# Thinning the cross-engine semaphore waits in the edge-max phase and the edge-hidden phase, with one reordering of TensorE stages

A Trainium2 kernel in raw Bass, reviewed for correctness before it was run.

## The reference

~~~python
import numpy as np
import jax
import jax.numpy as jnp
def _softmax(x, axis=-1):
    return jax.nn.softmax(x, axis=axis)
def _gelu(x):
    return jax.nn.gelu(x, approximate=True)
def _silu(x):
    return jax.nn.silu(x)
def _sigmoid(x):
    return jax.nn.sigmoid(x)
def _layernorm(x, axis=-1, eps=1e-05):
    m = jnp.mean(x, axis=axis, keepdims=True)
    v = jnp.var(x, axis=axis, keepdims=True)
    return (x - m) / jnp.sqrt(v + eps)
def _scatter_add(tgt, idx, src, axis=0):
    return tgt.at[idx].add(src)
def _segment_sum(src, seg, n):
    return jax.ops.segment_sum(src, seg, n)
kernel_name = 'mk_gnn_preln_d2_gnn_r8_f61d4e'
def setup_inputs(seed: int=0):
    np.random.seed(seed)
    _w = jnp.asarray
    def _rec_inputs():
        import jax
        import jax.numpy as jnp
        _gk = jax.random.key(seed)
        x = -0.000202 + 1 * jax.random.normal(jax.random.fold_in(_gk, 1), (12500, 64), jnp.float32)
        _s = jax.random.randint(jax.random.fold_in(_gk, 2), (100000,), 0, 12500, jnp.int32)
        _d = jax.random.randint(jax.random.fold_in(_gk, 3), (100000,), 0, 12500, jnp.int32)
        _loop = jnp.arange(12500, dtype=jnp.int32)
        src = jnp.concatenate([_s, _d, _loop])
        dst = jnp.concatenate([_d, _s, _loop])
        _o = jnp.argsort(dst, stable=True)
        src = src[_o]
        dst = dst[_o]
        edge_attr_64 = 0.000189758 + 1.00013 * jax.random.normal(jax.random.fold_in(_gk, 12), (212500, 64), jnp.float32)
        return (x, src, dst, edge_attr_64)
    x, src, dst, edge_attr_64 = _rec_inputs()
    def _L0_gnn_setup():
        import jax, jax.numpy as jnp
        import numpy as np
        N_NODES = 12500
        N_EDGES = 200000
        IN_CH = 64
        OUT_CH = 64
        key = jax.random.key(seed)
        ks = jax.random.split(key, 6)
        x = jax.random.normal(ks[0], (N_NODES, IN_CH), dtype=jnp.float32)
        edge_index = jax.random.randint(ks[1], (2, N_EDGES), 0, N_NODES, dtype=jnp.int64)
        W1 = jax.random.normal(ks[2], (2 * IN_CH, OUT_CH), dtype=jnp.float32) * (1.0 / np.sqrt(2 * IN_CH))
        b1 = jnp.zeros((OUT_CH,), dtype=jnp.float32)
        W2 = jax.random.normal(ks[3], (OUT_CH, OUT_CH), dtype=jnp.float32) * (1.0 / np.sqrt(OUT_CH))
        b2 = jnp.zeros((OUT_CH,), dtype=jnp.float32)
        return {'x': x, 'edge_index': edge_index, 'W1': W1, 'b1': b1, 'W2': W2, 'b2': b2}
    _L0_gnn_all = _L0_gnn_setup()
    _L0_gnn_in = {k: v for k, v in _L0_gnn_all.items() if k in ('W1', 'b1', 'W2', 'b2')}
    del _L0_gnn_all
    def _L1_gnn_setup():
        import jax, jax.numpy as jnp
        import numpy as np
        EPS = 1e-05
        def _bn(h, gamma, beta):
            mu = h.mean(axis=0)
            var = ((h - mu) ** 2).mean(axis=0)
            return (h - mu) * jax.lax.rsqrt(var + EPS) * gamma + beta
        def _mlp(h, W1, b1, g1, be1, W2, b2):
            h = h @ W1 + b1
            h = jax.nn.relu(_bn(h, g1, be1))
            return h @ W2 + b2
        key = jax.random.key(seed)
        ks = jax.random.split(key, 12)
        N, E = (6250, 100000)
        node_dim, edge_dim, hidden = (64, 64, 128)
        d_in1 = node_dim + edge_dim
        d_in2 = node_dim + hidden
        def lin(k, fi, fo):
            s = 1.0 / np.sqrt(fi)
            return jax.random.uniform(k, (fi, fo), jnp.float32, -s, s)
        inp = {'x': jax.random.normal(ks[0], (N, node_dim), jnp.float32), 'edge_index': jax.random.randint(ks[1], (2, E), 0, N, jnp.int32), 'edge_attr': jax.random.normal(ks[2], (E, edge_dim), jnp.float32), 'u': jax.random.normal(ks[3], (1, 16), jnp.float32), 'batch': jnp.zeros((N,), jnp.int32), 'W1a': lin(ks[4], d_in1, hidden), 'b1a': jnp.zeros((hidden,), jnp.float32), 'g1a': jnp.ones((hidden,), jnp.float32), 'be1a': jnp.zeros((hidden,), jnp.float32), 'W2a': lin(ks[5], hidden, hidden), 'b2a': jnp.zeros((hidden,), jnp.float32), 'W1b': lin(ks[6], d_in2, hidden), 'b1b': jnp.zeros((hidden,), jnp.float32), 'g1b': jnp.ones((hidden,), jnp.float32), 'be1b': jnp.zeros((hidden,), jnp.float32), 'W2b': lin(ks[7], hidden, node_dim), 'b2b': jnp.zeros((node_dim,), jnp.float32)}
        return inp
    _L1_gnn_all = _L1_gnn_setup()
    _L1_gnn_in = {k: v for k, v in _L1_gnn_all.items() if k in ('u', 'W1a', 'b1a', 'g1a', 'be1a', 'W2a', 'b2a', 'W1b', 'b1b', 'g1b', 'be1b', 'W2b', 'b2b')}
    del _L1_gnn_all
    return {'x': x, 'src': src, 'dst': dst, 'edge_attr_64': edge_attr_64, 'L0_gnn_W1': _L0_gnn_in['W1'], 'L0_gnn_b1': _L0_gnn_in['b1'], 'L0_gnn_W2': _L0_gnn_in['W2'], 'L0_gnn_b2': _L0_gnn_in['b2'], 'L1_gnn_u': _L1_gnn_in['u'], 'L1_gnn_W1a': _L1_gnn_in['W1a'], 'L1_gnn_b1a': _L1_gnn_in['b1a'], 'L1_gnn_g1a': _L1_gnn_in['g1a'], 'L1_gnn_be1a': _L1_gnn_in['be1a'], 'L1_gnn_W2a': _L1_gnn_in['W2a'], 'L1_gnn_b2a': _L1_gnn_in['b2a'], 'L1_gnn_W1b': _L1_gnn_in['W1b'], 'L1_gnn_b1b': _L1_gnn_in['b1b'], 'L1_gnn_g1b': _L1_gnn_in['g1b'], 'L1_gnn_be1b': _L1_gnn_in['be1b'], 'L1_gnn_W2b': _L1_gnn_in['W2b'], 'L1_gnn_b2b': _L1_gnn_in['b2b']}
def reference(x, src, dst, edge_attr_64, L0_gnn_W1, L0_gnn_b1, L0_gnn_W2, L0_gnn_b2, L1_gnn_u, L1_gnn_W1a, L1_gnn_b1a, L1_gnn_g1a, L1_gnn_be1a, L1_gnn_W2a, L1_gnn_b2a, L1_gnn_W1b, L1_gnn_b1b, L1_gnn_g1b, L1_gnn_be1b, L1_gnn_W2b, L1_gnn_b2b):
    import jax
    import jax.numpy as jnp
    def _L0_gnn_ref(x, edge_index, W1, b1, W2, b2):
        import jax, jax.numpy as jnp
        import numpy as np
        N_NODES = 12500
        N_EDGES = 200000
        IN_CH = 64
        OUT_CH = 64
        src = edge_index[0]
        dst = edge_index[1]
        x_i = x[dst]
        x_j = x[src]
        edge_features = jnp.concatenate([x_i, x_j - x_i], axis=-1)
        h = jax.nn.relu(edge_features @ W1 + b1)
        edge_messages = h @ W2 + b2
        out = jax.ops.segment_max(edge_messages, dst, num_segments=x.shape[0])
        return jnp.where(jnp.isfinite(out), out, jnp.zeros_like(out))
    def _L1_gnn_ref(x, edge_index, edge_attr, u, batch, W1a, b1a, g1a, be1a, W2a, b2a, W1b, b1b, g1b, be1b, W2b, b2b):
        import jax, jax.numpy as jnp
        import numpy as np
        EPS = 1e-05
        def _bn(h, gamma, beta):
            mu = h.mean(axis=0)
            var = ((h - mu) ** 2).mean(axis=0)
            return (h - mu) * jax.lax.rsqrt(var + EPS) * gamma + beta
        def _mlp(h, W1, b1, g1, be1, W2, b2):
            h = h @ W1 + b1
            h = jax.nn.relu(_bn(h, g1, be1))
            return h @ W2 + b2
        row, col = (edge_index[0], edge_index[1])
        out = jnp.concatenate([x[row], edge_attr], axis=1)
        out = _mlp(out, W1a, b1a, g1a, be1a, W2a, b2a)
        out = jax.ops.segment_sum(out, col, num_segments=x.shape[0])
        out = jnp.concatenate([x, out], axis=1)
        return _mlp(out, W1b, b1b, g1b, be1b, W2b, b2b)
    edge_index = jnp.stack([src, dst])
    batch0 = jnp.zeros((12500,), jnp.int32)
    h = jnp.maximum(_layernorm(x, axis=-1), 0.0)
    x = x + _L0_gnn_ref(h, edge_index, L0_gnn_W1, L0_gnn_b1, L0_gnn_W2, L0_gnn_b2)
    h = jnp.maximum(_layernorm(x, axis=-1), 0.0)
    x = x + _L1_gnn_ref(h, edge_index, edge_attr_64, L1_gnn_u, batch0, L1_gnn_W1a, L1_gnn_b1a, L1_gnn_g1a, L1_gnn_be1a, L1_gnn_W2a, L1_gnn_b2a, L1_gnn_W1b, L1_gnn_b1b, L1_gnn_g1b, L1_gnn_be1b, L1_gnn_W2b, L1_gnn_b2b)
    return x
_drawn_inputs = setup_inputs
def setup_inputs(seed=0):
    import zlib
    import numpy as np
    out = dict(_drawn_inputs(seed))
    spreads = {'L0_gnn_b1': (0.0, 0.1),
     'L0_gnn_b2': (0.0, 0.1),
     'L1_gnn_b1a': (0.0, 0.8),
     'L1_gnn_g1a': (1.0, 0.2),
     'L1_gnn_be1a': (0.0, 0.288),
     'L1_gnn_b2a': (0.0, 0.1),
     'L1_gnn_b1b': (0.0, 0.8),
     'L1_gnn_g1b': (1.0, 0.2),
     'L1_gnn_be1b': (0.0, 0.1),
     'L1_gnn_b2b': (0.0, 0.1)}
    factors = {}
    for name, (base, spread) in spreads.items():
        noise = np.random.default_rng([zlib.crc32(name.encode()), seed]).standard_normal(out[name].shape)
        drawn = base * np.exp(spread * noise) if base else spread * noise
        out[name] = jnp.asarray(drawn.astype(out[name].dtype))
    for name, factor in factors.items():
        out[name] = (out[name] * factor).astype(out[name].dtype)
    return out
~~~

## The kernel before

This version passed the check below.

Parts that the change does not touch are left out, as marked.

~~~python
from contextlib import ExitStack
import concourse.bass as bass
from concourse import mybir
P = 128
ALU = mybir.AluOpType
ACT = mybir.ActivationFunctionType
AX = mybir.AxisListType
F32 = mybir.dt.float32
BF16 = mybir.dt.bfloat16
I32 = mybir.dt.int32
I16 = mybir.dt.int16
BIG = 1.0e38
EPS = 1e-5
def at_least(eng, semaphore, value):
    if isinstance(value, int) and value <= 0:
        return
    eng.wait_ge(semaphore, value)
def at_least_apart(eng, semaphore, value, passed):
    at_least(eng, semaphore, value)
    if not isinstance(value, int):
        eng.sem_inc(passed, 1)
class Chain:
# ... lines 23 to 42 left out
def gnn_kernel(nc, x, src, dst, edge_attr, W1, b1, W2, b2, W1a, b1a, g1a, be1a, W2a, b2a,
               W1b, b1b, g1b, be1b, W2b, b2b, out):
    N, C = x.shape
    E = src.shape[0]
    HID = W1a.shape[1]
    assert C == 64 and HID == 128
    J = 4
    BLK = P * J
    STEP = 2 * BLK
    CHUNK_BITS = (4 * BLK).bit_length() - 1
    assert 4 * BLK == 1 << CHUNK_BITS
    CO = 2048
    NCO = -(-E // CO)
    EP = NCO * CO
    NBLK = EP // BLK
    HB = NBLK // 2
    MID = HB * BLK
    GRP = 256
    NGRP = EP // GRP
    PAD_DST = 2 ** 15 - 1
    NI = 100
    FULL_NI = N // P
    REST = N - FULL_NI * P
    NP = P * NI
    NODE_EVERY = 4
    NI_PAD = NBLK // NODE_EVERY
    assert NI <= NI_PAD
    assert FULL_NI < NI <= 128 and REST > 0 and NBLK % 8 == 0 and HB % 4 == 0
    FULL_CO = E // CO
    LAST_BLK = E // BLK
    TAIL = E - LAST_BLK * BLK
    assert LAST_BLK == NBLK - 1 and TAIL % J == 0 and TAIL > 0
    NB = 10
    NSTEP = NI // NB
    NS = 5
    SSTEP = NI // NS
    SLOTS = 4
    OUT_OF_RANGE = 1.0e6
    assert 3 * P < NBLK <= 4 * P and N < PAD_DST and NGRP <= 1024
    def dram(name, shape, dt=F32):
        return nc.dram_tensor(name, shape, dt, kind="Internal").ap()
# ... lines 84 to 91 left out
    CHUNK = 4 * BLK
# ... lines 93 to 96 left out
    with stack:
        def tensor(scope, name, shape, dt=F32):
            return scope.enter_context(nc.sbuf_tensor(name, shape, dt))
        def banks(scope, name, shape, dt=F32):
            return scope.enter_context(nc.psum_tensor(name, shape, dt))
        def sem(name):
            phase_sems.append(nc.alloc_semaphore(name))
# ... lines 104 to 123 left out
        src_at = NI_PAD * (C + 1)
        src_cols = node_sums[:, src_at:src_at + NBLK * J].bitcast(I32).rearrange("p (k j) -> p k j", j=J)
        spare_at = src_at + NBLK * J
        assert NI * P >= 2 * NI * C and NI * HID >= spare_at + 4 * BLK + CO + NI
        def norm_step(chain, k, stats, small, var_made, dev_made, made, result):
# ... lines 129 to 147 left out
        NORM_LINKS = NB + 7
# ... lines 149 to 156 left out
        with ExitStack() as s1:
# ... lines 158 to 205 left out
            HALF_CO = CO // GRP // 2
# ... lines 207 to 225 left out
            FILLS = EP * C // (P * CO)
            PIECE_BITS = (P * CO // C).bit_length() - 1
# ... lines 228 to 315 left out
            def _(pe):
# ... lines 317 to 327 left out
                pe.wait_ge(w_made, 1)
                def turn(r, s):
                    k = r * 2 + s
                    at_least(pe, normed_made, NB * (k + 1))
# ... lines 332 to 334 left out
                    mm.then_inc(normed_turned, 1)
                def product(r, s):
                    k = r * 2 + s
                    at_least(pe, normed_copied, k + 1)
# ... lines 339 to 343 left out
                    mm.then_inc(ab_made, 1)
                pipeline(pe, NSTEP, 2, [(0, turn), (0, product)])
                pe.wait_ge(start_made, SSTEP)
                pe.wait_ge(last_padded, 1)
# ... lines 348 to 350 left out
                for g in range(4):
                    rows = min(P, NBLK - g * P)
                    pe.wait_ge(src_f_made, g + 1)
                    at_least(pe, src_made, g)
# ... lines 355 to 358 left out
            def _(act):
# ... lines 360 to 365 left out
                for g in range(4):
                    rows = min(P, LAST_BLK - g * P)
                    act.dma_start(src_rows[0:rows, g, :],
                                  src[g * P * BLK:(g * P + rows) * BLK].rearrange("(p c) -> p c", c=BLK)).then_inc(src_in, 16)
                act.dma_start(src_rows[LAST_BLK - 3 * P:NBLK - 3 * P, 3, 0:TAIL],
                              src[LAST_BLK * BLK:E].rearrange("(p c) -> p c", p=1)).then_inc(src_in, 16)
                act.wait_ge(firsts_ready, 2)
# ... lines 373 to 407 left out
            def _(dve):
# ... lines 409 to 518 left out
                for g in range(4):
                    rows = min(P, NBLK - g * P)
                    dve.wait_ge(src_turned, g + 1)
                    nc.vector.tensor_copy(src_cols[:, g * P:g * P + rows, :],
                                          ps_src[:, :, 0:rows].rearrange("p j b -> p b j")).then_inc(src_made, 1)
        end_phase()
        with ExitStack() as s2:
            U = 4
# ... lines 527 to 542 left out
            gathered = [sem(f"gathered{i}") for i in range(U)]
            stored = [sem(f"stored{i}") for i in range(U)]
            (recv_turned, mask_spread, mask_copied, send_turned, fill_done, join_done, hidden_done, msg_done, max_done,
             back_turned, rows_made, w2_clear, w2_in) = (
                sem(n) for n in ("recv_turned", "mask_spread", "mask_copied", "send_turned", "fill_done", "join_done",
                                     "hidden_done", "msg_done", "max_done", "back_turned", "rows_made", "w2_clear", "w2_in"))
            fill_start = sem("fill_start")
            pool_passed, dve_passed = sem("pool_passed2"), sem("dve_passed2")
            block = s2.enter_context(nc.Block())
            @block.sync
            def _(sp):
                recv_v = recv_edges.rearrange("(k p j t) c -> p k (j t c)", p=P, j=J, t=2)
                max_v = max_edges.rearrange("(k p j t) c -> p k (j t c)", p=P, j=J, t=2)
                mask_v = same_max.rearrange("(t k c) -> t k c", t=2, k=HB)
                sp.wait_ge(w2_clear, 1)
                for h in range(2):
                    sp.dma_start(w2_twice[h * C:(h + 1) * C, h * C:(h + 1) * C], W2).then_inc(w2_in, 16)
                def load(r, s):
                    k = r * U + s
                    at_least(sp, recv_turned, k - U + 1)
                    sp.dma_start(recv_in[:, s, :, :].rearrange("p j c -> p (j c)"), recv_v[:, bass.ds(k, 1), :].rearrange("p a f -> p (a f)")).then_inc(loaded[s], 16)
                    at_least(sp, mask_spread, k - U + 1)
                    sp.dma_start(mask_in[:, s, :], mask_v[:, bass.ds(k, 1), :].rearrange("t a c -> t (a c)")).then_inc(loaded[s], 16)
                def store(r, s):
                    k = r * U + s
                    at_least(sp, rows_made, k + 1)
                    sp.dma_start(max_v[:, bass.ds(k, 1), :].rearrange("p a f -> p (a f)"), max_rows[:, s, :]).then_inc(stored[s], 16)
                pipeline(sp, HB, U, [(0, load), (3, store)])
                for s in range(U):
                    sp.wait_ge(stored[s], 16 * (HB // U))
            @block.gpsimd
            def _(pool):
                nc.gpsimd.memset(w2_twice[:, :], 0.0).then_inc(w2_clear, 1)
                def gather(r, s):
                    k = r * U + s
                    at_least_apart(pool, send_turned, k - U + 1, pool_passed)
                    for t in range(2):
                        for j in range(J):
                            pool.indirect_dma_start(out=send_in[:, s, j, t, :], out_offset=None, in_=send_table,
                                                    in_offset=bass.IndirectOffsetOnAxis(ap=src_cols[:, t * HB + k, j:j + 1], axis=0)
                                                    ).then_inc(gathered[s], 16)
                pipeline(pool, HB, U, [(0, gather)])
            @block.tensor
            def _(pe):
                def message(r, s):
                    k = r * U + s
                    at_least(pe, hidden_done, k + 1)
                    at_least(pe, max_done, k)
                    nc.tensor.matmul(ps_msg[:, :], w2_twice[:, :], hidden[:, s % 2, :], start=True, stop=True).then_inc(msg_done, 1)
                def turn_back(r, s):
                    k = r * U + s
                    at_least(pe, max_done, k + 1)
                    at_least(pe, rows_made, k - 1)
                    for j in range(J):
                        mm = nc.tensor.transpose(ps_back[s % 2][:, j, :], maxima[:, s % 2, j::J], ident[:, :])
                    mm.then_inc(back_turned, 1)
                def turn_in(r, s):
                    k = r * U + s
                    at_least(pe, loaded[s], 32 * (r + 1))
                    at_least(pe, fill_done, k - 1)
                    for j in range(J):
                        mm = nc.tensor.transpose(ps_recv[s % 2][:, j::J], recv_in[:, s, j, :], ident[:, :])
                    mm.then_inc(recv_turned, 1)
                    at_least(pe, mask_copied, k)
                    nc.tensor.matmul(ps_mask[:, :], sel2[:, :], mask_in[:, s, :], start=True, stop=True).then_inc(mask_spread, 1)
                    at_least(pe, gathered[s], 16 * 2 * J * (r + 1))
                    at_least(pe, join_done, k - 1)
                    for j in range(J):
                        mm = nc.tensor.transpose(ps_send[s % 2][:, j::J], send_in[:, s, j, :, :].rearrange("p t c -> p (t c)"), ident[:, :])
                    mm.then_inc(send_turned, 1)
                pe.wait_ge(w2_in, 32)
                pipeline(pe, HB, U, [(1, message), (2, turn_back), (0, turn_in)])
            @block.scalar
            def _(act):
                def copy_mask(r, s):
                    k = r * U + s
                    at_least(act, mask_spread, k + 1)
                    at_least(act, max_done, k - 1)
                    nc.scalar.copy(mask[:, s % 2, :], ps_mask[:, :]).then_inc(mask_copied, 1)
                def rows_out(r, s):
                    k = r * U + s
                    at_least(act, back_turned, k + 1)
                    at_least(act, stored[s], 16 * r)
                    nc.scalar.copy(max_rows[:, s, :], ps_back[s % 2][:, :, :].rearrange("p j q -> p (j q)")).then_inc(rows_made, 1)
                def relu(r, s):
                    k = r * U + s
                    at_least(act, join_done, k + 1)
                    at_least(act, msg_done, k - 1)
                    nc.scalar.activation(hidden[:, s % 2, :], joined[:, s % 2, :], ACT.Relu).then_inc(hidden_done, 1)
                pipeline(act, HB, U, [(2, copy_mask), (4, rows_out), (2, relu)])
            @block.vector
            def _(dve):
                nc.vector.memset(filled[:, 1, BLK - 1:BLK], -BIG).then_inc(fill_start, 1)
                nc.vector.memset(maxima[:, 1, BLK - 1:BLK], -BIG).then_inc(fill_start, 1)
                dve.wait_ge(fill_start, 2)
                def maximum(r, s):
                    k = r * U + s
                    at_least(dve, msg_done, k + 1)
                    at_least(dve, back_turned, k - 1)
                    at_least(dve, max_done, k)
                    nc.vector.tensor_tensor_scan(maxima[:, s % 2, :], mask[:, s % 2, :], ps_msg[:, :],
                                                 maxima[:, 1 - s % 2, BLK - 1:BLK], ALU.min, ALU.max).then_inc(max_done, 1)
                def fill(r, s):
                    k = r * U + s
                    at_least(dve, recv_turned, k + 1)
                    at_least(dve, mask_copied, k + 1)
                    at_least(dve, fill_done, k)
                    nc.vector.tensor_tensor_scan(filled[:, s % 2, :], mask[:, s % 2, :], ps_recv[s % 2][:, :],
                                                 filled[:, 1 - s % 2, BLK - 1:BLK], ALU.min, ALU.max).then_inc(fill_done, 1)
                def join(r, s):
                    k = r * U + s
                    at_least(dve, send_turned, k + 1)
                    at_least(dve, fill_done, k + 1)
                    at_least(dve, hidden_done, k - 1)
                    nc.vector.tensor_tensor(joined[:, s % 2, :], filled[:, s % 2, :], ps_send[s % 2][:, :], ALU.add).then_inc(join_done, 1)
                pipeline(dve, HB, U, [(1, maximum), (0, fill), (0, join)])
        end_phase()
        with ExitStack() as s3:
            max_in = tensor(s3, "max_in", [P, 2, NB, C])
            node_idx = tensor(s3, "node_idx", [P, 2, NB], I32)
            mid_max = tensor(s3, "mid_max", [P, C])
            b2_all = tensor(s3, "b2_all", [P, C])
            with_mid = tensor(s3, "with_mid", [P, NB, C])
            stats = tensor(s3, "stats3", [P, NB, 6])
            small = tensor(s3, "small3", [P, 8, NB])
            normed = tensor(s3, "normed3", [P, 2, NB, C])
            table_rows = tensor(s3, "table_rows", [P, 2, NB, C])
            max_got = [sem(f"max_got{i}") for i in range(2)]
            table_out = [sem(f"table_out{i}") for i in range(2)]
            idx_copied, mid_in, max_used, var_made, dev_made, normed_made, relu_made, kept = (
                sem(n) for n in ("idx_copied3", "mid_in3", "max_used", "var_made3", "dev_made3", "normed_made3", "relu_made3", "kept"))
            pool_passed, dve_passed = sem("pool_passed3"), sem("dve_passed3")
            block = s3.enter_context(nc.Block())
            @block.sync
            def _(sp):
                table_v = norm_table.rearrange("(i p) c -> p i c", p=P)
                sp.dma_start(mid_max[:, :], max_edges[2 * (MID - 1):2 * MID - 1, :].rearrange("a c -> (a c)").partition_broadcast(P)).then_inc(mid_in, 16)
                sp.dma_start(b2_all[:, :], b2.partition_broadcast(P)).then_inc(mid_in, 16)
                def store(r, s):
                    k = r * 2 + s
                    at_least(sp, relu_made, k + 1)
                    sp.dma_start(table_v[:, bass.ds(k * NB, NB), :], table_rows[:, s, :, :]).then_inc(table_out[s], 16)
                pipeline(sp, NSTEP, 2, [(0, store)])
                for s in range(2):
                    sp.wait_ge(table_out[s], 16 * (NSTEP // 2))
            @block.gpsimd
            def _(pool):
                def gather(r, s):
                    k = r * 2 + s
                    at_least(pool, max_got[s], 16 * NB * r)
                    nc.gpsimd.tensor_copy(node_idx[:, s, :], end_row[:, bass.ds(k * NB, NB)]).then_inc(idx_copied, 1)
                    at_least(pool, idx_copied, k + 1)
                    at_least_apart(pool, max_used, k - 1, pool_passed)
                    for i in range(NB):
                        pool.indirect_dma_start(out=max_in[:, s, i, :], out_offset=None, in_=max_edges,
# ... lines 698 to 738 left out
        with ExitStack() as s4:
            U = 8
            H = U // 2
# ... lines 742 to 744 left out
            hid = tensor(s4, "hid", [P, U // 4, 4, BLK])
            stats = tensor(s4, "stats4", [P, NBLK, 6])
            w1a = tensor(s4, "w1a", [P, HID])
            vec = tensor(s4, "vec4", [P, 3])
# ... lines 749 to 761 left out
            ps_node_h = banks(s4, "ps_node_h", [P, P])
            cleared, prep_in, w_turned, w_copied, w_multiplied, w_ready, node_taken, node_turned, node_copied, node_multiplied, node_made = (
                sem(n + "4") for n in ("cleared", "prep_in", "w_turned", "w_copied", "w_multiplied", "w_ready", "node_taken", "node_turned", "node_copied",
                                       "node_multiplied", "node_made"))
            loaded = [sem(f"loaded4_{i}") for i in range(U)]
            gathered = [sem(f"gathered4_{i}") for i in range(U)]
            stored = [sem(f"stored4_{i}") for i in range(U // 4)]
            w_in, turned, copied, multiplied, hid_made, stats_made, root_ready, root_made = (
                sem(n + "4") for n in ("w_in", "turned", "copied", "multiplied", "hid_made", "stats_made", "root_ready", "root_made"))
            edge_copied = sem("edge_copied")
            pool_passed, dve_passed = sem("pool_passed4"), sem("dve_passed4")
            block = s4.enter_context(nc.Block())
            @block.sync
            def _(sp):
# ... lines 776 to 779 left out
                    for n, v in enumerate((b1a, g1a, be1a)):
                        sp.dma_start(vec[:, n:n + 1], v.rearrange("(p a) -> p a", a=1)).then_inc(w_in, 16)
                sp.dma_start(w2a[:, :], W2a).then_inc(prep_in, 16)
                sp.dma_start(w1b_low[:, :], W1b[C:C + HID, :]).then_inc(prep_in, 16)
                sp.wait_ge(cleared, 2)
                sp.dma_start(w1b_top[0:C, :], W1b[0:C, :]).then_inc(prep_in, 16)
                with nc.allow_non_contiguous_dma(reason="one element per partition"):
                    sp.dma_start(b2a_col[:, C:C + 1], b2a.rearrange("(p a) -> p a", a=1)).then_inc(prep_in, 16)
                    sp.dma_start(b1b_col[:, :], b1b.rearrange("(p a) -> p a", a=1)).then_inc(prep_in, 16)
                def load(r, s):
                    k = r * U + s
                    at_least(sp, edge_copied, k - U + 1)
                    if isinstance(k, int) and k == LAST_BLK:
                        sp.dma_start(edge_in[0:TAIL // J, s, :, :].rearrange("p j c -> p (j c)"), edge_attr[LAST_BLK * BLK:E, :].rearrange("(p j) c -> p (j c)", j=J)).then_inc(loaded[s], 16)
                    else:
                        sp.dma_start(edge_in[:, s, :, :].rearrange("p j c -> p (j c)"), attr_v[:, bass.ds(k, 1), :].rearrange("p a f -> p (a f)")).then_inc(loaded[s], 16)
                def store(r, s):
                    if s % 4 != 3:
                        return
                    at_least(sp, hid_made, r * U + s + 1)
                    sp.dma_start(hid_v[:, bass.ds(r * (U // 4) + s // 4, 1), :].rearrange("p a f -> p (a f)"),
                                 hid[:, s // 4, :, :].rearrange("p b q -> p (b q)")).then_inc(stored[s // 4], 16)
                pipeline(sp, NBLK, U, [(0, load), (5, store)])
                for q in range(U // 4):
                    sp.wait_ge(stored[q], 16 * (NBLK // U))
            @block.gpsimd
            def _(pool):
                def gather(r, s):
                    k = r * U + s
                    at_least_apart(pool, turned, k - U + 1, pool_passed)
                    for j in range(J):
                        pool.indirect_dma_start(out=pairs[:, s, j, 0:C], out_offset=None, in_=norm_table,
                                                in_offset=bass.IndirectOffsetOnAxis(ap=src_cols[:, k, j:j + 1], axis=0)
                                                ).then_inc(gathered[s], 16)
                pipeline(pool, NBLK, U, [(0, gather)])
            @block.tensor
            def _(pe):
                def turn(r, s):
                    k = r * U + s
                    at_least(pe, edge_copied, k + 1)
                    at_least(pe, gathered[s], 16 * J * (r + 1))
                    at_least(pe, copied, k - 1)
                    for j in range(J):
                        mm = nc.tensor.transpose(ps_pairs[s % 2][:, j::J], pairs[:, s, j, :], ident[:, :])
                    mm.then_inc(turned, 1)
                def product(r, s):
                    k = r * U + s
                    at_least(pe, copied, k + 1)
                    at_least(pe, hid_made, k - 1)
                    nc.tensor.matmul(ps_hid[s % 2][:, :], w1a[:, :], pairs_t[:, s % 2, :], start=True, stop=True).then_inc(multiplied, 1)
                def turn_node(r, s):
                    if s % NODE_EVERY:
                        return
                    i, q = r * (U // NODE_EVERY) + s // NODE_EVERY, s // NODE_EVERY
                    at_least(pe, node_taken, i + 1)
                    at_least(pe, node_copied, i)
                    nc.tensor.transpose(ps_node_t[0:C + 1, :], node_in[:, q, :], ident[:, :]).then_inc(node_turned, 1)
                def product_node(r, s):
                    if s % NODE_EVERY:
                        return
                    i, q = r * (U // NODE_EVERY) + s // NODE_EVERY, s // NODE_EVERY
                    at_least(pe, node_copied, i + 1)
                    if not (isinstance(i, int) and i > NI):
                        at_least(pe, node_made, i)
                    nc.tensor.matmul(ps_node_h[:, :], w_norm[:, :], node_t[:, q, :], start=True, stop=True).then_inc(node_multiplied, 1)
                pe.wait_ge(prep_in, 16 * 5)
                nc.tensor.transpose(ps_node_t[:, :], w2a[:, :], ident[:, :]).then_inc(w_turned, 1)
                pe.wait_ge(w_copied, 1)
                nc.tensor.matmul(ps_node_h[:, :], w2a_t[:, :], w1b_low[:, :], start=True, stop=True).then_inc(w_multiplied, 1)
                nc.tensor.matmul(ps_node_t[0:C + 1, :], b2a_col[:, :], w1b_low[:, :], start=True, stop=True).then_inc(w_multiplied, 1)
                pe.wait_ge(w_ready, 2)
                pe.wait_ge(w_in, 64)
                pipeline(pe, NBLK, U, [(0, turn), (1, product), (0, turn_node), (NODE_EVERY, product_node)])
            @block.scalar
            def _(act):
                def copy(r, s):
                    k = r * U + s
                    at_least(act, turned, k + 1)
                    at_least(act, multiplied, k - 1)
                    nc.scalar.copy(pairs_t[:, s % 2, :], ps_pairs[s % 2][:, :]).then_inc(copied, 1)
                def copy_edge(r, s):
                    k = r * U + s
                    at_least(act, loaded[s], 16 * (r + 1))
                    at_least(act, turned, k - U + 1)
                    nc.scalar.copy(pairs[:, s, :, C:2 * C], edge_in[:, s, :, :]).then_inc(edge_copied, 1)
                def take_node(r, s):
                    if s % NODE_EVERY:
                        return
                    i, q = r * (U // NODE_EVERY) + s // NODE_EVERY, s // NODE_EVERY
                    at_least(act, node_turned, i - 1)
                    nc.scalar.copy(node_in[:, q, :], norm_deg[:, bass.ds(i, 1), :].rearrange("p a c -> p (a c)")).then_inc(node_taken, 1)
                def copy_node(r, s):
                    if s % NODE_EVERY:
                        return
                    i, q = r * (U // NODE_EVERY) + s // NODE_EVERY, s // NODE_EVERY
                    at_least(act, node_turned, i + 1)
                    at_least(act, node_multiplied, i - 1)
                    nc.scalar.copy(node_t[:, q, :], ps_node_t[0:C + 1, :]).then_inc(node_copied, 1)
                def bias_node(r, s):
                    if s % NODE_EVERY:
                        return
                    i = r * (U // NODE_EVERY) + s // NODE_EVERY
                    at_least(act, node_multiplied, i + 1)
                    if isinstance(i, int) and i >= NI:
                        return
                    nc.scalar.activation(hid2[:, bass.ds(i * P, P)], ps_node_h[:, :], ACT.Identity, bias=b1b_col[:, 0:1]).then_inc(node_made, 1)
                def prepare():
                    act.wait_ge(w_turned, 1)
                    nc.scalar.copy(w2a_t[:, :], ps_node_t[:, :]).then_inc(w_copied, 1)
                    act.wait_ge(w_multiplied, 2)
                    nc.scalar.copy(w_sum[:, :], ps_node_h[:, :]).then_inc(w_ready, 1)
                def take_node_first(r, s):
                    if r == 0 and s == H:
                        prepare()
                    take_node(r, s)
                pipeline(act, NBLK, U, [(0, take_node_first), (H - 1, copy_edge), (H, copy), (H, copy_node), (U, bias_node)])
                act.wait_ge(root_ready, 1)
                nc.scalar.activation(sums[:, 3:4], sums[:, 2:3], ACT.Sqrt).then_inc(root_made, 1)
            @block.vector
            def _(dve):
                def finish(r, s):
                    k = r * U + s
                    at_least(dve, multiplied, k + 1)
                    at_least(dve, stored[s // 4], 16 * r)
                    part = hid[:, s // 4, s % 4, :]
                    nc.vector.tensor_scalar(part, ps_hid[s % 2][:, :], vec[:, 0:1], None, ALU.add).then_inc(hid_made, 1)
                    at_least_apart(dve, hid_made, k + 1, dve_passed)
                    valid = TAIL if isinstance(k, int) and k == LAST_BLK else BLK
                    nc.vector.bn_stats(stats[:, bass.ds(k, 1), :].rearrange("p a q -> p (a q)"), part[:, 0:valid]).then_inc(stats_made, 1)
                nc.vector.memset(w1b_top[:, :], 0.0).then_inc(cleared, 1)
                nc.vector.memset(b2a_col[:, :], 0.0).then_inc(cleared, 1)
                dve.wait_ge(w_multiplied, 2)
                nc.vector.tensor_tensor(w_norm[:, :], ps_node_t[0:C + 1, :], w1b_top[:, :], ALU.add).then_inc(w_ready, 1)
                dve.wait_ge(w_in, 64)
                pipeline(dve, NBLK, U, [(0, finish)])
                dve.wait_ge(stats_made, NBLK)
                affine_of_norm(Chain(dve, sem("affine4")), root_ready, root_made, stats[:, :, :].rearrange("p k q -> p (k q)"),
                               sums, gain[:, 0:1], shift[:, 0:1], vec[:, 1:2], vec[:, 2:3])
        end_phase()
        with ExitStack() as s5:
            U = 12
            R = 3
            HR = 4
            JS = CHUNK // P
            HALF = CHUNK // 2
            CHUNKS = EP // CHUNK
            hid = tensor(s5, "hid5", [P, HR, CHUNK])
            masks = tensor(s5, "masks5", [NCO, CO], BF16)
            row_of = tensor(s5, "row_of", [P, P], BF16)
            total = tensor(s5, "total", [P, 2, CHUNK])
            rows = tensor(s5, "rows5", [P, R, JS * HID])
            ps_mask = [banks(s5, f"ps_mask5_{b}", [P, HALF]) for b in range(2)]
            ps_back = [banks(s5, f"ps_back5_{b}", [P, HALF]) for b in range(2)]
            loaded = [sem(f"loaded5_{i}") for i in range(HR)]
            stored = [sem(f"stored5_{i}") for i in range(R)]
            begun, masks_in, mask_spread, relu_done, sum_done, back_turned, rows_made = (
                sem(n + "5") for n in ("begun", "masks_in", "mask_spread", "relu_done", "sum_done", "back_turned", "rows_made"))
            chunks_out, sums_got, pool_passed = sem("chunks_out"), sem("sums_got"), sem("pool_passed5")
            block = s5.enter_context(nc.Block())
            @block.sync
            def _(sp):
                hid_v = hid_edges.rearrange("k p c -> p k c")
                sum_v = sum_edges.rearrange("(k p j) c -> p k (j c)", p=P, j=JS)
                def load(r, s):
                    k = r * U + s
# ... lines 945 to 948 left out
                def confirm(r, s):
                    sp.wait_ge(stored[s % R], 16 * (r * (U // R) + s // R + 1))
                    sp.sem_inc(chunks_out, 1)
                def store(r, s):
                    k = r * U + s
                    at_least(sp, rows_made, 2 * (k + 1))
                    sp.dma_start(sum_v[:, bass.ds(k, 1), :].rearrange("p a f -> p (a f)"), rows[:, s % R, :]).then_inc(stored[s % R], 16)
                pipeline(sp, CHUNKS, U, [(5, store), (0, load), (8, confirm)])
            @block.gpsimd
# ... lines 958 to 966 left out
            def _(pe):
# ... lines 968 to 977 left out
                def turn_back(r, s, h):
# ... lines 979 to 982 left out
                    for j in range(JS // 2):
                        mm = nc.tensor.transpose(ps_back[h][:, j * P:(j + 1) * P], total[:, s % 2, h * (JS // 2) + j::JS], ident[:, :])
                    mm.then_inc(back_turned, 1)
                pe.wait_ge(begun, 2)
                pe.wait_ge(masks_in, 16)
# ... lines 988 to 990 left out
            def _(act):
# ... lines 992 to 996 left out
                def rows_out(r, s, h):
                    k = r * U + s
                    at_least(act, back_turned, 2 * k + h + 1)
                    if h == 0:
                        at_least(act, stored[s % R], 16 * (r * (U // R) + s // R))
                    nc.scalar.copy(rows[:, s % R, h * HALF:(h + 1) * HALF], ps_back[h][:, :]).then_inc(rows_made, 1)
                pipeline(act, CHUNKS, U, [(0, lambda r, s: relu(r, s, 0)), (2, lambda r, s: rows_out(r, s, 0)),
                                          (0, lambda r, s: relu(r, s, 1)), (2, lambda r, s: rows_out(r, s, 1))])
            @block.vector
            def _(dve):
# ... lines 1007 to 1009 left out
                def running_sum(r, s, h):
# ... lines 1011 to 1013 left out
                    if h == 0:
                        at_least(dve, back_turned, 2 * (k - 1))
                    at_least(dve, sum_done, 2 * k + h)
                    before = total[:, 1 - s % 2, CHUNK - 1:CHUNK] if h == 0 else total[:, s % 2, HALF - 1:HALF]
# ... lines 1018 to 1022 left out
        with ExitStack() as s6:
            NC = 5
            STEPS = NI // NC
# ... lines 1026 to 1033 left out
            Q = 4
# ... lines 1035 to 1040 left out
            out_done = [sem(f"out_done{i}") for i in range(Q)]
            (w_in, sum_scaled, sums_turned, sum_copied, multiplied, hid_made, stats_made, root_ready, root_made, affine_ready,
             relu_done, out_multiplied, partial_made, result_made) = (
                sem(n + "6") for n in ("w_in", "sum_scaled", "sums_turned", "sum_copied", "multiplied", "hid_made", "stats_made",
                                       "root_ready", "root_made", "affine_ready", "relu_done", "out_multiplied", "partial_made",
                                       "result_made"))
# ... lines 1047 to 1078 left out
            def _(pe):
                def turn(r, s):
                    k = r * 2 + s
                    at_least(pe, sum_scaled, k + 1)
# ... lines 1083 to 1085 left out
                    mm.then_inc(sums_turned, 1)
                def product(r, s):
                    k = r * 2 + s
                    at_least(pe, sum_copied, k + 1)
                    at_least(pe, hid_made, k - 1)
                    for a, b in ((0, 512), (512, NC * P)):
                        mm = nc.tensor.matmul(ps_hid[s][:, a:b], w_sum[:, :], sum_t[:, s, a:b], start=True, stop=True)
                    mm.then_inc(multiplied, 1)
                pipeline(pe, STEPS, 2, [(0, turn), (1, product)])
                pe.wait_ge(w_in, 16 * 4)
                def last_product(r, s):
# ... lines 1097 to 1104 left out
            def _(act):
                def copy_sum(r, s):
                    k = r * 2 + s
                    at_least(act, sums_turned, k + 1)
                    at_least(act, multiplied, k - 1)
                    nc.scalar.copy(sum_t[:, s, :], ps_turned[s][:, 0:NC * P]).then_inc(sum_copied, 1)
                pipeline(act, STEPS, 2, [(0, copy_sum)])
# ... lines 1112 to 1121 left out
            def _(dve):
                def finish(r, s):
                    k = r * 2 + s
                    at_least(dve, multiplied, k + 1)
                    part = hid2[:, bass.ds(k * NC * P, NC * P)]
                    nc.vector.tensor_tensor(part, ps_hid[s][:, 0:NC * P], part, ALU.add).then_inc(hid_made, 1)
# ... lines 1128 to 1150 left out
_INS = ["x", "src", "dst", "edge_attr_64", "L0_gnn_W1", "L0_gnn_b1", "L0_gnn_W2", "L0_gnn_b2", "L1_gnn_W1a", "L1_gnn_b1a",
        "L1_gnn_g1a", "L1_gnn_be1a", "L1_gnn_W2a", "L1_gnn_b2a", "L1_gnn_W1b", "L1_gnn_b1b", "L1_gnn_g1b", "L1_gnn_be1b",
        "L1_gnn_W2b", "L1_gnn_b2b"]
_OUTS = [((12500, 64), "float32")]
def kernel(**inputs):
# ... lines 1156 to 1161 left out
    for name in _INS:
        a = _np.ascontiguousarray(inputs[name])
        arrays[f"in_{name}_dram"] = a
        args.append(nc.dram_tensor(f"in_{name}_dram", a.shape, _mybir.dt.from_np(a.dtype), kind="ExternalInput").ap())
    for i, (shape, dtype) in enumerate(_OUTS):
        dt = _mybir.dt.from_np(_np.dtype(dtype))
        args.append(nc.dram_tensor(f"out_{i}_dram", shape, dt, kind="ExternalOutput").ap())
# ... lines 1169 to 1173 left out
~~~

## The change

The two long edge pipelines (phase 2, the segment-max pass, and phase 4, the hidden-layer pass) carry many semaphore waits that other waits already imply. The change removes waits whose order follows from a stage run earlier on the same engine or from a chain through another engine. In phase 4, `product_node` moves ahead of `turn_node`, so that its wait on `node_copied` also covers the reuse of `ps_node_t`. `turn_back` keeps its own wait only for the last block, and `finish` waits for the store once per group of four blocks.

~~~diff
--- before.py
+++ after.py
@@ -590,24 +590,22 @@
                     at_least(pe, max_done, k)
                     nc.tensor.matmul(ps_msg[:, :], w2_twice[:, :], hidden[:, s % 2, :], start=True, stop=True).then_inc(msg_done, 1)
                 def turn_back(r, s):
                     k = r * U + s
-                    at_least(pe, max_done, k + 1)
+                    if k == HB - 1:
+                        at_least(pe, max_done, k + 1)
                     at_least(pe, rows_made, k - 1)
                     for j in range(J):
                         mm = nc.tensor.transpose(ps_back[s % 2][:, j, :], maxima[:, s % 2, j::J], ident[:, :])
                     mm.then_inc(back_turned, 1)
                 def turn_in(r, s):
                     k = r * U + s
                     at_least(pe, loaded[s], 32 * (r + 1))
-                    at_least(pe, fill_done, k - 1)
                     for j in range(J):
                         mm = nc.tensor.transpose(ps_recv[s % 2][:, j::J], recv_in[:, s, j, :], ident[:, :])
                     mm.then_inc(recv_turned, 1)
-                    at_least(pe, mask_copied, k)
                     nc.tensor.matmul(ps_mask[:, :], sel2[:, :], mask_in[:, s, :], start=True, stop=True).then_inc(mask_spread, 1)
                     at_least(pe, gathered[s], 16 * 2 * J * (r + 1))
-                    at_least(pe, join_done, k - 1)
                     for j in range(J):
                         mm = nc.tensor.transpose(ps_send[s % 2][:, j::J], send_in[:, s, j, :, :].rearrange("p t c -> p (t c)"), ident[:, :])
                     mm.then_inc(send_turned, 1)
                 pe.wait_ge(w2_in, 32)
@@ -616,9 +614,8 @@
             def _(act):
                 def copy_mask(r, s):
                     k = r * U + s
                     at_least(act, mask_spread, k + 1)
-                    at_least(act, max_done, k - 1)
                     nc.scalar.copy(mask[:, s % 2, :], ps_mask[:, :]).then_inc(mask_copied, 1)
                 def rows_out(r, s):
                     k = r * U + s
                     at_least(act, back_turned, k + 1)
@@ -626,9 +623,8 @@
                     nc.scalar.copy(max_rows[:, s, :], ps_back[s % 2][:, :, :].rearrange("p j q -> p (j q)")).then_inc(rows_made, 1)
                 def relu(r, s):
                     k = r * U + s
                     at_least(act, join_done, k + 1)
-                    at_least(act, msg_done, k - 1)
                     nc.scalar.activation(hidden[:, s % 2, :], joined[:, s % 2, :], ACT.Relu).then_inc(hidden_done, 1)
                 pipeline(act, HB, U, [(2, copy_mask), (4, rows_out), (2, relu)])
             @block.vector
             def _(dve):
@@ -637,24 +633,21 @@
                 dve.wait_ge(fill_start, 2)
                 def maximum(r, s):
                     k = r * U + s
                     at_least(dve, msg_done, k + 1)
-                    at_least(dve, back_turned, k - 1)
                     at_least(dve, max_done, k)
                     nc.vector.tensor_tensor_scan(maxima[:, s % 2, :], mask[:, s % 2, :], ps_msg[:, :],
                                                  maxima[:, 1 - s % 2, BLK - 1:BLK], ALU.min, ALU.max).then_inc(max_done, 1)
                 def fill(r, s):
                     k = r * U + s
-                    at_least(dve, recv_turned, k + 1)
                     at_least(dve, mask_copied, k + 1)
                     at_least(dve, fill_done, k)
                     nc.vector.tensor_tensor_scan(filled[:, s % 2, :], mask[:, s % 2, :], ps_recv[s % 2][:, :],
                                                  filled[:, 1 - s % 2, BLK - 1:BLK], ALU.min, ALU.max).then_inc(fill_done, 1)
                 def join(r, s):
                     k = r * U + s
                     at_least(dve, send_turned, k + 1)
                     at_least(dve, fill_done, k + 1)
-                    at_least(dve, hidden_done, k - 1)
                     nc.vector.tensor_tensor(joined[:, s % 2, :], filled[:, s % 2, :], ps_send[s % 2][:, :], ALU.add).then_inc(join_done, 1)
                 pipeline(dve, HB, U, [(1, maximum), (0, fill), (0, join)])
         end_phase()
         with ExitStack() as s3:
@@ -817,9 +810,8 @@
                 def turn(r, s):
                     k = r * U + s
                     at_least(pe, edge_copied, k + 1)
                     at_least(pe, gathered[s], 16 * J * (r + 1))
-                    at_least(pe, copied, k - 1)
                     for j in range(J):
                         mm = nc.tensor.transpose(ps_pairs[s % 2][:, j::J], pairs[:, s, j, :], ident[:, :])
                     mm.then_inc(turned, 1)
                 def product(r, s):
@@ -830,10 +822,8 @@
                 def turn_node(r, s):
                     if s % NODE_EVERY:
                         return
                     i, q = r * (U // NODE_EVERY) + s // NODE_EVERY, s // NODE_EVERY
-                    at_least(pe, node_taken, i + 1)
-                    at_least(pe, node_copied, i)
                     nc.tensor.transpose(ps_node_t[0:C + 1, :], node_in[:, q, :], ident[:, :]).then_inc(node_turned, 1)
                 def product_node(r, s):
                     if s % NODE_EVERY:
                         return
@@ -848,33 +838,29 @@
                 nc.tensor.matmul(ps_node_h[:, :], w2a_t[:, :], w1b_low[:, :], start=True, stop=True).then_inc(w_multiplied, 1)
                 nc.tensor.matmul(ps_node_t[0:C + 1, :], b2a_col[:, :], w1b_low[:, :], start=True, stop=True).then_inc(w_multiplied, 1)
                 pe.wait_ge(w_ready, 2)
                 pe.wait_ge(w_in, 64)
-                pipeline(pe, NBLK, U, [(0, turn), (1, product), (0, turn_node), (NODE_EVERY, product_node)])
+                pipeline(pe, NBLK, U, [(0, turn), (1, product), (NODE_EVERY, product_node), (0, turn_node)])
             @block.scalar
             def _(act):
                 def copy(r, s):
                     k = r * U + s
                     at_least(act, turned, k + 1)
-                    at_least(act, multiplied, k - 1)
                     nc.scalar.copy(pairs_t[:, s % 2, :], ps_pairs[s % 2][:, :]).then_inc(copied, 1)
                 def copy_edge(r, s):
                     k = r * U + s
                     at_least(act, loaded[s], 16 * (r + 1))
-                    at_least(act, turned, k - U + 1)
                     nc.scalar.copy(pairs[:, s, :, C:2 * C], edge_in[:, s, :, :]).then_inc(edge_copied, 1)
                 def take_node(r, s):
                     if s % NODE_EVERY:
                         return
                     i, q = r * (U // NODE_EVERY) + s // NODE_EVERY, s // NODE_EVERY
-                    at_least(act, node_turned, i - 1)
                     nc.scalar.copy(node_in[:, q, :], norm_deg[:, bass.ds(i, 1), :].rearrange("p a c -> p (a c)")).then_inc(node_taken, 1)
                 def copy_node(r, s):
                     if s % NODE_EVERY:
                         return
                     i, q = r * (U // NODE_EVERY) + s // NODE_EVERY, s // NODE_EVERY
                     at_least(act, node_turned, i + 1)
-                    at_least(act, node_multiplied, i - 1)
                     nc.scalar.copy(node_t[:, q, :], ps_node_t[0:C + 1, :]).then_inc(node_copied, 1)
                 def bias_node(r, s):
                     if s % NODE_EVERY:
                         return
@@ -899,9 +885,10 @@
             def _(dve):
                 def finish(r, s):
                     k = r * U + s
                     at_least(dve, multiplied, k + 1)
-                    at_least(dve, stored[s // 4], 16 * r)
+                    if s % 4 == 0:
+                        at_least(dve, stored[s // 4], 16 * r)
                     part = hid[:, s // 4, s % 4, :]
                     nc.vector.tensor_scalar(part, ps_hid[s % 2][:, :], vec[:, 0:1], None, ALU.add).then_inc(hid_made, 1)
                     at_least_apart(dve, hid_made, k + 1, dve_passed)
                     valid = TAIL if isinstance(k, int) and k == LAST_BLK else BLK
~~~

## The check

The check is the build for the chip, then a run in the instruction-level simulator with its race detector on. The run must end, and the outputs must be finite and agree with the reference within bounds. The ways it can end:

A. it passes
B. a data race: two accesses to the same memory (SBUF, PSUM or DRAM) that nothing orders, a PSUM bank conflict among them
C. a semaphore race: a wait that different increments can meet, or an increment or clear that is not ordered with a wait and can change what the wait sees
D. deadlock or hang: instructions wait on each other for ever, whether the build finds the cycle, the simulator stops, or the run times out
E. NaN or inf turns up in an output or on the way
F. wrong values: finite, but they differ from the reference by more than the check allows
G. a read of memory that was never written or still holds another tile's data, or an access out of bounds
H. the build refuses the kernel: no space, an operand or instruction that the hardware rules do not allow, or a check of the builder such as low-precision accumulation
I. the chip stops the program with an error

## The review, before the run

`pipeline` is not shown. The review takes it to run the stages of a tick in list order, each on block tick − lag, with the first and last rounds unrolled. `k == LAST_BLK` in `load` needs the last round to be static. The sizes are NBLK = 416, HB = 208 and NI_PAD = 104.

**Phase 2, TensorE.** Tick k runs `message(k-1)`, `turn_back(k-2)`, `turn_in(k)`.
- `message(k-1)` waits `hidden_done >= k`. That implies `relu(k-1)`, then `join(k-1)`, `fill(k-1)` and `copy_mask(k-1)`.
- So `join_done`, `fill_done` and `mask_copied` are all at least k. The removed waits needed k-1, k-1 and k, so `ps_recv`, `ps_mask` and `ps_send` are free.
- `turn_back(k-2)` needs `max_done >= k-1`, which `message(k-1)` has just awaited. `turn_back(207)` runs at tick 209 with no message before it, and `if k == HB - 1` restores the wait there.
- For a loop-valued `k` the comparison is a Python test on a runtime value. The passing kernel already holds a test of the same form, `if r == 0 and s == H`.

**Phase 2, ScalarE and VectorE.**
- `copy_mask(k)` overwrites the mask read by `maximum(k-2)`. It waits `mask_spread >= k+1`, which TensorE signals after `message(k-1)` saw `max_done >= k-1`.
- `relu(k)` overwrites what `message(k-2)` read. `message(k-2)`, `maximum(k-2)`, `message(k-1)`, `send_turned(k)`, `join(k)` form a full chain.
- `maximum(k)` overwrites what `turn_back(k-2)` read. `rows_out(k-2)` precedes `relu(k)` in ScalarE tick k+2 and waits `back_turned >= k-1`. `hidden_done` and `msg_done` carry that on.
- `fill(k)` reads `ps_recv` without awaiting `recv_turned`. The recv transposes precede the mask matmul on TensorE, and `mask_copied` follows that matmul. This needs in-order completion. The Trainium skill ("TensorE: Matmul & The Clock Gate") says matmuls start and end in program order, and four transposes with one increment already relied on it.
- `join(k)` needs `relu(k-2)`. `send_turned(k)` follows `message(k-1)`, which saw `hidden_done >= k`.

**Phase 4.**
- `turn(k)` needs `copied >= k-1`, which `product(k-2)` awaited one tick earlier.
- `copy(k)` overwrites `pairs_t` read by `product(k-2)`. That matmul precedes `turn(k)` on TensorE, so `turned >= k+1` covers it.
- `copy_edge(k)` needs `turned >= k-7`. `copy(k-2)`, one ScalarE tick earlier, awaited k-1.
- `take_node(i)`, at tick 4i, needs `node_turned >= i-1`. `copy_node(i-2)`, at tick 4i-4, awaited exactly that.
- `copy_node(i)` needs `node_multiplied >= i-1`. `bias_node(i-2)`, at tick 4i, awaited it.
- `turn_node(i)` needs `node_copied >= i`. The reordered `product_node(i-1)` awaits it in the same tick. For i = 0, `w_ready` 2 protects `ps_node_t`.
- `finish` for s % 4 = 1..3 follows the s % 4 = 0 call that awaited the same `stored[s // 4]` value.

**Deadlock.** `product_node(i-1)` waits for `copy_node(i-1)` and `bias_node(i-2)`, both in ScalarE tick 4i. These need only TensorE work from tick 4i-4. `turn(4i)` already forces ScalarE to reach tick 4i+3, so the swap adds no cycle. `node_made` tops out at 100, and the `i > NI` guard remains.

**Semaphores.** DMA counts and slot-reuse waits (`loaded`, `gathered`, `stored`) are unchanged in value. `node_taken` now has no waiter, and the last four counts of `recv_turned` have none. Both are single-engine counters followed by awaited increments from the same engine.

**Least trusted.** `turn_node(i)` reads `node_in` without awaiting `node_taken`. `take_node(i)` runs in ScalarE tick 4i and `copy_edge(4i)` in tick 4i+3. `turn(4i)` awaits `edge_copied >= 4i+1`. This rests on ScalarE completing in order. The Trainium skill ("PSUM — Partial Sum Buffer") calls that queue strict FIFO, so the later increment should cover the earlier copy.

No shape, dtype, index or arithmetic changes.

A 86%, B 8%, C 1%, D 1%, E 0.5%, F 1%, G 1%, H 1%, I 0.5%.

Forecast: A.

## The result

The version passed the check. It also gave the right result on a Trainium2 chip.

## An earlier try

An earlier version of this change failed with a data race:

~~~text
RaceCondition: Single-core race (core 0)
WRITE(maxima) without proper synchronization with prior op READ(maxima) which is PE instruction #3087, but this WRITE is only synchronized with PE instructions through #3082.
Prior Instruction I-13079 :  PE Matmult wait:S[rows_made]>=206 out=[dt.float32@ps_back1_set:[[512, 128], [1, 128]]] in=[dt.float32@ident_set:[[128, 128], [1, 128]], dt.float32@maxima_set+512:[[1024, 128], [4, 128]]] start_tensor_calc=True stop_tensor_calc=True is_transpose=True tile_size=(128, 128) tile_position=(0, 0) 
Current Instruction I-16411 : DVE TensorScalarPtr wait:S[max_done]>=207 out=[dt.float32@maxima_set+512:[[1024, 128], [1, 512]]] in=[dt.float32@mask_set+512:[[1024, 128], [1, 512]], dt.float32@maxima_set+511:[[1024, 128], [1, 1]], dt.float32@ps_msg_set:[[512, 128], [1, 512]]] op0=AluOpType.min reverse0=False op1=AluOpType.max reverse1=False apply_transpose=False is_tensor_scalar_addr=False is_scalar_tensor_tensor=True is_tensor_tensor_scan=True negate_second_output=False  update:S[max_done]++1
~~~

From that version to this one:

~~~diff
--- before.py
+++ after.py
@@ -585,18 +585,20 @@
             @block.tensor
             def _(pe):
                 def message(r, s):
                     k = r * U + s
                     at_least(pe, hidden_done, k + 1)
                     at_least(pe, max_done, k)
                     nc.tensor.matmul(ps_msg[:, :], w2_twice[:, :], hidden[:, s % 2, :], start=True, stop=True).then_inc(msg_done, 1)
                 def turn_back(r, s):
                     k = r * U + s
+                    if k == HB - 1:
+                        at_least(pe, max_done, k + 1)
                     at_least(pe, rows_made, k - 1)
                     for j in range(J):
                         mm = nc.tensor.transpose(ps_back[s % 2][:, j, :], maxima[:, s % 2, j::J], ident[:, :])
                     mm.then_inc(back_turned, 1)
                 def turn_in(r, s):
                     k = r * U + s
                     at_least(pe, loaded[s], 32 * (r + 1))
                     for j in range(J):
                         mm = nc.tensor.transpose(ps_recv[s % 2][:, j::J], recv_in[:, s, j, :], ident[:, :])
~~~

## Which parts matter

Each of these was run through the same check:

- the change without its part at lines 594 to 602 (from `at_least(pe, max_done, k + 1)`) of the kernel before: passed the check
- the change without its part at lines 606 to 630 (from `at_least(pe, mask_copied, k)`) of the kernel before: passed the check
- the change without its part at lines 641 to 656 (from `at_least(dve, back_turned, k - 1)`) of the kernel before: passed the check

## Why

The text of `pipeline` is not printed. The trips below follow from its lags: stage (lag, f) runs block tick − lag, in list order. HB is 208.

**The end of the max pass, which the earlier try decides.** In TensorE tick k+2, `message(k+1)` runs just before `turn_back(k)`. It awaits `at_least(pe, max_done, k)` with its own block number, which is `max_done >= k+1`. That is what `turn_back(k)` needs, for k up to 206.

`turn_back(207)` runs at tick 209, where no message is left. The earlier try had no wait on `max_done` there.
- Its report names a PE read of `maxima_set+512` waiting `rows_made>=206`. That is `turn_back` with k − 1 = 206, so k = 207.
- The write waits `max_done>=207`, so it is `maximum(207)`. The read came before the write that should feed it.
- The write is ordered with PE only through #3082. If that is `message(207)`, four transposes of `turn_back(206)` follow, and #3087 is the first of `turn_back(207)`.

The line `if k == HB - 1:` with `at_least(pe, max_done, k + 1)` is the only difference from that try, and the version passes. It adds no cycle: `maximum(207)` needs `message(207)`, which stands earlier on TensorE.

**Slots and banks of phase 2.**
- `message(k-1)` awaits `hidden_done >= k`. Through `relu`, `join`, `fill` and `copy_mask` this frees `ps_recv`, `ps_mask` and `ps_send` for `turn_in(k)`, which has that message before it for every k from 1 on; `turn_in(0)` reuses nothing.
- `copy_mask(k)` follows `mask_spread >= k+1`, signalled after that message saw `max_done >= k-1`. So the mask slot is free.
- `maximum(k)` follows `message(k)`, which on TensorE comes after `turn_back(k-2)`.
- `fill(k)` gets `ps_recv` through `mask_copied`. The recv transposes precede the mask matmul, and the Trainium skill ("TensorE: Matmul & The Clock Gate") has matmuls complete in program order.

Three runs each restored one group of these waits and passed. So no group of removals depends on another being made. None of them takes a phase 4 edit out.

**Phase 4.**
- `turn_node(i)` overwrites `ps_node_t`, read by `copy_node(i-1)`. In the new list `product_node(i-1)` runs just before it in tick 4i and awaits `node_copied >= i`. With the old list order the transpose would precede that wait, but `copy_node(i-1)` runs in ScalarE tick 4i, before `copy_edge(4i)` in tick 4i+3, and `turn(4i)` awaits `edge_copied >= 4i+1`, so by that chain the order would still hold (not run).
- `turn_node(i)` reads `node_in`. `take_node(i)` runs in ScalarE tick 4i, `copy_edge(4i)` in tick 4i+3, and `turn(4i)` awaits `edge_copied >= 4i+1`. `product_node(i-1)` gives a second cover: it awaits `copy_node(i-1)`, which follows `take_node(i)` in ScalarE tick 4i. For i = 0, the wait on `w_ready` does, since `prepare` follows `take_node(0)`.
- `copy_node(i)` reuses a `node_t` slot read by `product_node(i-2)`. `bias_node(i-2)` has awaited `node_multiplied >= i-1`, because its wait stands before its early `return` for `i >= NI`. The order does not rest on that alone: `copy_node(i)` still awaits `node_turned >= i+1`, and `product_node(i-2)` runs in TensorE tick 4i-4, before `turn_node(i)`.
- `turn(k)` is covered by `product(k-2)`, `copy(k)` by `turned >= k+1`, and `copy_edge(k)` by `copy(k-2)` one tick before.
- `finish` awaits the same `stored[s // 4]` value once per group of four.

**Not settled.** No run takes the phase 4 edits apart. Their safety rests on the whole version passing and on the chains above.

## On a chip

The version gave the right result on a Trainium2 chip, but that run does not show that every timing is safe. Several orders now rest on one engine completing its own work in order. The Trainium skill ("PSUM — Partial Sum Buffer") states program-order completion for matmuls and a strict FIFO queue for ScalarE; that a later ScalarE increment covers an earlier ScalarE write is inferred from the latter.

## The review in hindsight

The forecast of A was right. The deciding step was the drain count: "`turn_back(207)` runs at tick 209 with no message before it, and `if k == HB - 1` restores the wait there." That is exactly the trip at which the earlier try raced, counted here from the lags alone.

The review also took each removed wait to the wait that now stands in for it, with block numbers, and saw that after the swap `product_node(i-1)` awaits what `turn_node(i)` needs for `ps_node_t`. It did not note that `turn(4i)`, through `edge_copied`, covers that order too.

It gave its least trust to `turn_node` reading `node_in` and left 8% for a race. No run bears on that place by itself. The only failure shown was at the tail of phase 2, which the review had already closed. No real flaw stands out.

## What to carry to other kernels

When a wait is removed because an earlier stage of the same engine has awaited the same value, check the first and last trips of the software pipeline. In the drain the earlier stage may no longer run while the later one still does, as `turn_back(207)` showed. Name, for each removed wait, the stage and trip that replaces it, and check that it comes earlier in that engine's order or is reached by a chain of awaited increments. Treat the order of stages within a tick as part of the synchronization.
